# Second adapter product (W2) reorganised: hT made stationary, result rows copied by ScalarE and turned back on TensorE through C2

A Trainium2 kernel in raw Bass, reviewed for correctness before it was run.

## The reference

~~~python
import numpy as np
import jax
import jax.numpy as jnp
def _softmax(x, axis=-1):
    return jax.nn.softmax(x, axis=axis)
def _gelu(x):
    return jax.nn.gelu(x, approximate=True)
def _silu(x):
    return jax.nn.silu(x)
def _sigmoid(x):
    return jax.nn.sigmoid(x)
def _layernorm(x, axis=-1, eps=1e-05):
    m = jnp.mean(x, axis=axis, keepdims=True)
    v = jnp.var(x, axis=axis, keepdims=True)
    return (x - m) / jnp.sqrt(v + eps)
def _scatter_add(tgt, idx, src, axis=0):
    return tgt.at[idx].add(src)
def _segment_sum(src, seg, n):
    return jax.ops.segment_sum(src, seg, n)
kernel_name = 'mk_cond_resid_d4_seqx_r2_f6d737'
def setup_inputs(seed: int=0):
    np.random.seed(seed)
    _w = jnp.asarray
    def _rec_inputs():
        import jax
        import jax.numpy as jnp
        _rk = jax.random.key(seed)
        x = 4.136e-05 + 0.9999 * jax.random.normal(jax.random.fold_in(_rk, 1), (8, 512, 512), jnp.float32)
        _lenS = 512 - jax.random.randint(jax.random.fold_in(_rk, 7), (8,), 0, max(1, 512 // 4) + 1, jnp.int32)
        _lenS2 = 512 - jax.random.randint(jax.random.fold_in(_rk, 8), (8,), 0, max(1, 512 // 4) + 1, jnp.int32)
        cond_1024 = -0.00608245 + 1.00131 * jax.random.normal(jax.random.fold_in(_rk, 11), (8, 512), jnp.float32)
        return (x, cond_1024)
    x, cond_1024 = _rec_inputs()
    def _L0_cond_setup():
        import jax, jax.numpy as jnp
        import numpy as np
        B, T, D_IN, V_IN, E = (64, 128, 512, 512, 512)
        key = jax.random.key(seed)
        ks = jax.random.split(key, 16)
        s = 0.01
        return {'video': jax.random.normal(ks[0], (B, V_IN), jnp.float32), 'seq': jax.random.normal(ks[1], (B, T, D_IN), jnp.float32), 'W_z': jax.random.normal(ks[2], (D_IN, E), jnp.float32) * s, 'U_z': jax.random.normal(ks[3], (E, E), jnp.float32) * s, 'C_z': jax.random.normal(ks[4], (V_IN, E), jnp.float32) * s, 'b_z': jnp.zeros((E,), jnp.float32), 'W_r': jax.random.normal(ks[5], (D_IN, E), jnp.float32) * s, 'U_r': jax.random.normal(ks[6], (E, E), jnp.float32) * s, 'C_r': jax.random.normal(ks[7], (V_IN, E), jnp.float32) * s, 'b_r': jnp.zeros((E,), jnp.float32), 'W': jax.random.normal(ks[8], (D_IN, E), jnp.float32) * s, 'U': jax.random.normal(ks[9], (E, E), jnp.float32) * s, 'C': jax.random.normal(ks[10], (V_IN, E), jnp.float32) * s, 'b': jnp.zeros((E,), jnp.float32)}
    _L0_cond_all = _L0_cond_setup()
    _L0_cond_in = {k: v for k, v in _L0_cond_all.items() if k in ('W_z', 'U_z', 'C_z', 'b_z', 'W_r', 'U_r', 'C_r', 'b_r', 'W', 'U', 'C', 'b')}
    del _L0_cond_all
    def _L1_cond_setup():
        import jax, jax.numpy as jnp
        import numpy as np
        key = jax.random.key(seed)
        ks = jax.random.split(key, 8)
        B, L, D, N, K = (4, 2048, 512, 64, 4)
        return {'x': jax.random.normal(ks[0], (B, L, D), dtype=jnp.float32), 'conv_w': jax.random.normal(ks[1], (K, 1, D), dtype=jnp.float32) * 0.1, 'conv_b': jnp.zeros((D,), dtype=jnp.float32), 'Wp': jax.random.normal(ks[2], (D, 2 * N), dtype=jnp.float32) * (1.0 / np.sqrt(D)), 'bp': jnp.zeros((2 * N,), dtype=jnp.float32), 'Ws': jax.random.normal(ks[3], (D, N), dtype=jnp.float32) * (1.0 / np.sqrt(D)), 'bs': jnp.zeros((N,), dtype=jnp.float32), 'A_log': jax.random.normal(ks[4], (N,), dtype=jnp.float32) * 0.02, 'dt_log': jax.random.normal(ks[5], (N,), dtype=jnp.float32) * 0.02, 'Wo': jax.random.normal(ks[6], (N, D), dtype=jnp.float32) * (1.0 / np.sqrt(N)), 'bo': jnp.zeros((D,), dtype=jnp.float32)}
    _L1_cond_all = _L1_cond_setup()
    _L1_cond_in = {k: v for k, v in _L1_cond_all.items() if k in ('conv_b', 'Wp', 'bp', 'Ws', 'bs', 'A_log', 'dt_log', 'Wo', 'bo')}
    del _L1_cond_all
    def _L2_cond_setup():
        import jax, jax.numpy as jnp
        import numpy as np
        LATENT = 512
        key = jax.random.key(seed)
        k1, k2, k3, k4 = jax.random.split(key, 4)
        B, T, D = (64, 256, LATENT)
        h_t = jax.random.normal(k1, (B, D), dtype=jnp.float32)
        z = jax.random.normal(k2, (B, T, D), dtype=jnp.float32)
        bound = 1.0 / np.sqrt(2 * D)
        W = jax.random.uniform(k3, (D, 2 * D), minval=-bound, maxval=bound, dtype=jnp.float32)
        b = jax.random.uniform(k4, (D,), minval=-bound, maxval=bound, dtype=jnp.float32)
        alpha = jnp.full((D,), 0.1, dtype=jnp.float32)
        return {'h_t': h_t, 'z': z, 'W': W, 'b': b, 'alpha': alpha}
    _L2_cond_all = _L2_cond_setup()
    _L2_cond_in = {k: v for k, v in _L2_cond_all.items() if k in ('W', 'b', 'alpha')}
    del _L2_cond_all
    def _L3_cond_setup():
        import jax, jax.numpy as jnp
        import numpy as np
        RANK = 8
        LN_EPS = 1e-05
        key = jax.random.key(seed)
        ks = jax.random.split(key, 8)
        B, T, D = (16, 512, 512)
        A = 512
        I = 512
        OUT = D * RANK * 4
        s = 0.02
        return {'x': jax.random.normal(ks[0], (B, T, D), jnp.float32), 'ada_emb': jax.random.normal(ks[1], (B, A), jnp.float32), 'base_up': jax.random.normal(ks[2], (D, D), jnp.float32) * s, 'base_down': jax.random.normal(ks[3], (D, D), jnp.float32) * s, 'ln_gamma': jnp.ones((A,), jnp.float32), 'ln_beta': jnp.zeros((A,), jnp.float32), 'W1': jax.random.normal(ks[4], (A, I), jnp.float32) / np.sqrt(A), 'bias1': jnp.zeros((I,), jnp.float32), 'W2': jax.random.normal(ks[5], (I, OUT), jnp.float32) / np.sqrt(I), 'bias2': jnp.zeros((OUT,), jnp.float32)}
    _L3_cond_all = _L3_cond_setup()
    _L3_cond_in = {k: v for k, v in _L3_cond_all.items() if k in ('base_up', 'base_down', 'ln_gamma', 'ln_beta', 'W1', 'bias1', 'W2', 'bias2')}
    del _L3_cond_all
    return {'x': x, 'cond_1024': cond_1024, 'L0_cond_W_z': _L0_cond_in['W_z'], 'L0_cond_U_z': _L0_cond_in['U_z'], 'L0_cond_C_z': _L0_cond_in['C_z'], 'L0_cond_b_z': _L0_cond_in['b_z'], 'L0_cond_W_r': _L0_cond_in['W_r'], 'L0_cond_U_r': _L0_cond_in['U_r'], 'L0_cond_C_r': _L0_cond_in['C_r'], 'L0_cond_b_r': _L0_cond_in['b_r'], 'L0_cond_W': _L0_cond_in['W'], 'L0_cond_U': _L0_cond_in['U'], 'L0_cond_C': _L0_cond_in['C'], 'L0_cond_b': _L0_cond_in['b'], 'L1_cond_conv_b': _L1_cond_in['conv_b'], 'L1_cond_Wp': _L1_cond_in['Wp'], 'L1_cond_bp': _L1_cond_in['bp'], 'L1_cond_Ws': _L1_cond_in['Ws'], 'L1_cond_bs': _L1_cond_in['bs'], 'L1_cond_A_log': _L1_cond_in['A_log'], 'L1_cond_dt_log': _L1_cond_in['dt_log'], 'L1_cond_Wo': _L1_cond_in['Wo'], 'L1_cond_bo': _L1_cond_in['bo'], 'L2_cond_W': _L2_cond_in['W'], 'L2_cond_b': _L2_cond_in['b'], 'L2_cond_alpha': _L2_cond_in['alpha'], 'L3_cond_base_up': _L3_cond_in['base_up'], 'L3_cond_base_down': _L3_cond_in['base_down'], 'L3_cond_ln_gamma': _L3_cond_in['ln_gamma'], 'L3_cond_ln_beta': _L3_cond_in['ln_beta'], 'L3_cond_W1': _L3_cond_in['W1'], 'L3_cond_bias1': _L3_cond_in['bias1'], 'L3_cond_W2': _L3_cond_in['W2'], 'L3_cond_bias2': _L3_cond_in['bias2']}
def reference(x, cond_1024, L0_cond_W_z, L0_cond_U_z, L0_cond_C_z, L0_cond_b_z, L0_cond_W_r, L0_cond_U_r, L0_cond_C_r, L0_cond_b_r, L0_cond_W, L0_cond_U, L0_cond_C, L0_cond_b, L1_cond_conv_b, L1_cond_Wp, L1_cond_bp, L1_cond_Ws, L1_cond_bs, L1_cond_A_log, L1_cond_dt_log, L1_cond_Wo, L1_cond_bo, L2_cond_W, L2_cond_b, L2_cond_alpha, L3_cond_base_up, L3_cond_base_down, L3_cond_ln_gamma, L3_cond_ln_beta, L3_cond_W1, L3_cond_bias1, L3_cond_W2, L3_cond_bias2):
    import jax
    import jax.numpy as jnp
    def _L0_cond_ref(video, seq, W_z, U_z, C_z, b_z, W_r, U_r, C_r, b_r, W, U, C, b):
        import jax, jax.numpy as jnp
        import numpy as np
        B, T, D_IN, V_IN, E = (64, 128, 512, 512, 512)
        vz = video @ C_z + b_z
        vr = video @ C_r + b_r
        vh = video @ C + b
        xz = jnp.einsum('btd,de->bte', seq, W_z)
        xr = jnp.einsum('btd,de->bte', seq, W_r)
        xh = jnp.einsum('btd,de->bte', seq, W)
        def step(h, xs):
            xzt, xrt, xht = xs
            z = jax.nn.sigmoid(xzt + h @ U_z + vz)
            r = jax.nn.sigmoid(xrt + h @ U_r + vr)
            hh = jnp.tanh(xht + r * h @ U + vh)
            h_new = (1.0 - z) * h + z * hh
            return (h_new, h_new)
        h0 = jnp.zeros((seq.shape[0], U.shape[0]), seq.dtype)
        xs = (jnp.swapaxes(xz, 0, 1), jnp.swapaxes(xr, 0, 1), jnp.swapaxes(xh, 0, 1))
        _, out_t = jax.lax.scan(step, h0, xs)
        return jnp.swapaxes(out_t, 0, 1)
    def _L1_cond_ref(x, conv_w, conv_b, Wp, bp, Ws, bs, A_log, dt_log, Wo, bo):
        import jax, jax.numpy as jnp
        import numpy as np
        B, L, D = x.shape
        K = conv_w.shape[0]
        N = Ws.shape[1]
        x_pad = jnp.pad(x, ((0, 0), (K - 1, 0), (0, 0)))
        conv = conv_b + sum((x_pad[:, k:k + L, :] * conv_w[k, 0] for k in range(K)))
        proj = conv @ Wp + bp
        B_t = jax.nn.softplus(proj[..., :N])
        C_t = jnp.tanh(proj[..., N:])
        u = x @ Ws + bs
        A = -jax.nn.softplus(A_log)
        dt = jax.nn.softplus(dt_log)
        decay = 1.0 + dt * A
        def step(state, inputs):
            u_t, b_t, c_t = inputs
            state = decay * state + dt * b_t * u_t
            return (state, c_t * state)
        init = jnp.zeros((B, N), dtype=x.dtype)
        xs = tuple((jnp.swapaxes(a, 0, 1) for a in (u, B_t, C_t)))
        _, ys = jax.lax.scan(step, init, xs, unroll=4)
        y = jnp.swapaxes(ys, 0, 1)
        return y @ Wo + bo
    def _L2_cond_ref(h_t, z, W, b, alpha):
        import jax, jax.numpy as jnp
        import numpy as np
        LATENT = 512
        D = h_t.shape[-1]
        Wh = W[:, :D]
        Wz = W[:, D:]
        leak = 1.0 - alpha
        def step(h, z_t):
            gate = jax.nn.sigmoid(h @ Wh.T + z_t @ Wz.T + b)
            h_new = jnp.tanh(h * leak + gate * z_t)
            return (h_new, h_new)
        _, hs = jax.lax.scan(step, h_t, jnp.swapaxes(z, 0, 1))
        return jnp.swapaxes(hs, 0, 1)
    def _L3_cond_ref(x, ada_emb, base_up, base_down, ln_gamma, ln_beta, W1, bias1, W2, bias2):
        import jax, jax.numpy as jnp
        import numpy as np
        RANK = 8
        LN_EPS = 1e-05
        B, T, D = x.shape
        R = RANK
        mu = jnp.mean(ada_emb, axis=-1, keepdims=True)
        var = jnp.mean(jnp.square(ada_emb - mu), axis=-1, keepdims=True)
        c = (ada_emb - mu) / jnp.sqrt(var + LN_EPS) * ln_gamma + ln_beta
        h = jax.nn.gelu(c @ W1 + bias1, approximate=False)
        w = h @ W2 + bias2
        a1, b1, a2, b2 = [t.reshape(B, D, R) for t in jnp.split(w, 4, axis=-1)]
        u = jnp.einsum('btd,bdr->btr', x, a2)
        mid = jnp.einsum('btd,dl->btl', x, base_down) + jnp.einsum('btr,blr->btl', u, b2)
        mid = jax.nn.gelu(mid, approximate=False)
        v = jnp.einsum('blr,btl->btr', b1, mid)
        out = jnp.einsum('btl,kl->btk', mid, base_up) + jnp.einsum('bkr,btr->btk', a1, v)
        return x + out
    x = x + _L0_cond_ref(cond_1024, x, L0_cond_W_z, L0_cond_U_z, L0_cond_C_z, L0_cond_b_z, L0_cond_W_r, L0_cond_U_r, L0_cond_C_r, L0_cond_b_r, L0_cond_W, L0_cond_U, L0_cond_C, L0_cond_b)
    x = x + _L1_cond_ref(x, cond_1024[:, None, :], L1_cond_conv_b, L1_cond_Wp, L1_cond_bp, L1_cond_Ws, L1_cond_bs, L1_cond_A_log, L1_cond_dt_log, L1_cond_Wo, L1_cond_bo)
    x = x + _L2_cond_ref(cond_1024, x, L2_cond_W, L2_cond_b, L2_cond_alpha)
    x = x + _L3_cond_ref(x, cond_1024, L3_cond_base_up, L3_cond_base_down, L3_cond_ln_gamma, L3_cond_ln_beta, L3_cond_W1, L3_cond_bias1, L3_cond_W2, L3_cond_bias2)
    return x
_drawn_inputs = setup_inputs
def setup_inputs(seed=0):
    import zlib
    import numpy as np
    out = dict(_drawn_inputs(seed))
    spreads = {'L0_cond_b_z': (0.0, 0.8),
     'L0_cond_b_r': (0.0, 2.0),
     'L0_cond_b': (0.0, 0.1),
     'L1_cond_conv_b': (0.0, 0.1),
     'L1_cond_bp': (0.0, 0.1),
     'L1_cond_bs': (0.0, 0.1),
     'L1_cond_bo': (0.0, 0.1),
     'L2_cond_alpha': (0.10000000149011612, 0.6),
     'L3_cond_ln_gamma': (1.0, 0.2),
     'L3_cond_ln_beta': (0.0, 0.1),
     'L3_cond_bias1': (0.0, 0.1),
     'L3_cond_bias2': (0.0, 0.1)}
    factors = {'L0_cond_U_z': 8.0,
     'L0_cond_C_z': 2.82,
     'L0_cond_W_r': 32.289,
     'L0_cond_U_r': 200.0,
     'L0_cond_C_r': 43.074,
     'L1_cond_A_log': 6.424,
     'L1_cond_dt_log': 4.698,
     'L2_cond_b': 41.971,
     'L3_cond_base_up': 3.816,
     'L3_cond_base_down': 3.698}
    for name, (base, spread) in spreads.items():
        noise = np.random.default_rng([zlib.crc32(name.encode()), seed]).standard_normal(out[name].shape)
        drawn = base * np.exp(spread * noise) if base else spread * noise
        out[name] = jnp.asarray(drawn.astype(out[name].dtype))
    for name, factor in factors.items():
        out[name] = (out[name] * factor).astype(out[name].dtype)
    return out
~~~

## The kernel before

This version passed the check below.

Parts that the change does not touch are left out, as marked.

~~~python
import concourse.bass as bass
from concourse import mybir
from contextlib import ExitStack
B, T, E, P = 8, 512, 512, 128
KT = E // P
STEPS = 16
TOK = STEPS * B
CHUNKS = T // STEPS
TAPS = B
HIST = (TAPS - 1) * B
N1 = 64
RANK = 8
LR = RANK * B
PIECES = 4 * RANK
SLOTS = 4
PARTS = 3
GR, GZ, GH, GG = range(4)
(V_BZ, V_BR, V_B, V_CONVB, V_BO, V_L2B, V_ALPHA, V_GAMMA, V_BETA, V_BIAS1) = range(10)
V_BIAS2 = 10 * KT
V_COND = V_BIAS2 + PIECES * KT
V_ALL = V_COND + KT * B
(S_BPB, S_BPC, S_BS, S_ALOG, S_DTLOG) = range(5)
LN_EPS = 1e-5
SERIES = 7
K_SOFT = 6 + SERIES
K_L1 = K_SOFT + 5
K_F = 2
def four_layer_kernel(nc, x_in, w_stage, w2_in, w_proj, vecs_in, cond_in, wp_in, ws_in, wo_in, small_in, out):
    fp32, bf16 = mybir.dt.float32, mybir.dt.bfloat16
    ALU, ACT, AX = mybir.AluOpType, mybir.ActivationFunctionType, mybir.AxisListType
    with ExitStack() as ctx:
        def sb(name, shape, dt=fp32):
            return ctx.enter_context(nc.sbuf_tensor(name, shape, dt))
        def bank(name):
            return ctx.enter_context(nc.psum_tensor(name, [P, 512], fp32))
        def sem(name):
            return ctx.enter_context(nc.semaphore(name))
        U = sb("U", [P, 4, PARTS, KT, E], bf16)
        PW = sb("PW", [P, 6, KT, E])
        W_R, W_Z, W_H, W_G, W_DOWN, W_UP = range(6)
        WP = sb("WP", [P, KT, 2 * N1])
        WS = sb("WS", [P, KT, N1])
        WO = sb("WO", [N1, E])
        stage = sb("stage", [P, SLOTS, KT, E])
        vecs = sb("vecs", [P, V_ALL])
        small = sb("small", [N1, 5])
        identf = sb("identf", [P, P])
        identb = sb("identb", [P, P], bf16)
        batchmask = sb("batchmask", [LR, B])
        vbias = sb("vbias", [P, 3, KT, B])
        leak = sb("leak", [P, KT])
        zeros = sb("zeros", [P, KT])
        dec_dt = sb("dec_dt", [N1, 2])
        decmask = sb("decmask", [N1, B, STEPS])
        sp2 = sb("sp2", [N1, 6, 2])
        lns = sb("lns", [B, 4])
        cT = sb("cT", [P, KT, B])
        cTg = sb("cTg", [P, KT, B])
        hpre = sb("hpre", [P, KT, B])
        hT = sb("hT", [P, KT, B])
        lowrank = sb("lowrank", [P, PIECES, KT, B])
        A2 = sb("A2", [P, KT, RANK, B])
        B1 = sb("B1", [P, KT, RANK, B])
        A1B2 = sb("A1B2", [P, 2, KT, RANK, B])
        A1T = sb("A1T", [LR, E])
        B2T = sb("B2T", [LR, E])
        HS = sb("HS", [P, PARTS, KT, B])
        RH = sb("RH", [P, PARTS, KT, B])
        HG = sb("HG", [P, PARTS, KT, B])
        SR, SZ, SH, SG = (sb(n, [P, KT, B]) for n in ("SR", "SZ", "SH", "SG"))
        RT, ZT, HT, GT = (sb(n, [P, KT, B]) for n in ("RT", "ZT", "HT", "GT"))
        ZC, ZH, HL, ZX, GX, GP = (sb(n, [P, KT, B]) for n in ("ZC", "ZH", "HL", "ZX", "GX", "GP"))
        X = sb("X", [P, 2, KT, TOK])
        X1 = sb("X1", [P, 2, KT, HIST + TOK])
        F = sb("F", [P, 4, PARTS, KT, TOK])
        CONV = sb("CONV", [P, KT, TOK])
        CM = sb("CM", [P, 2, TOK])
        X2 = sb("X2", [P, KT, TOK])
        X3 = sb("X3", [P, KT, TOK])
        MT = sb("MT", [P, KT, TOK])
        OUTB = sb("OUTB", [P, KT, TOK])
# ... lines 82 to 84 left out
        VV = sb("VV", [N1, B, STEPS])
        YS = sb("YS", [N1, B, STEPS])
        UM = sb("UM", [LR, TOK])
        VM = sb("VM", [LR, TOK])
        A = [bank("A0"), bank("A1")]
        Z, G = bank("Z"), bank("G")
        C0, C1, C2, C3 = (bank(f"C{i}") for i in range(4))
        ident_set = sem("ident_set")
        vecs_loaded = sem("vecs_loaded")
# ... lines 94 to 97 left out
        idents = sem("idents")
        hi_done = sem("hi_done")
        rem_done = sem("rem_done")
        mid_done3 = sem("mid_done3")
        split_done = sem("split_done")
        cond_prod_done = sem("cond_prod_done")
        ln_var = sem("ln_var")
        ln_root = sem("ln_root")
        ln_ready = sem("ln_ready")
        ct_prod_done = sem("ct_prod_done")
        ct_ready = sem("ct_ready")
        h_prod_done = sem("h_prod_done")
        h_pre_ready = sem("h_pre_ready")
        ht_ready = sem("ht_ready")
        w2_done = sem("w2_done")
        lr_evac = sem("lr_evac")
        pro_chain = sem("pro_chain")
        lr_packed = sem("lr_packed")
        lrt_done = sem("lrt_done")
        lrt_evac = sem("lrt_evac")
        pro_abs = sem("pro_abs")
        pro_sig = sem("pro_sig")
        preR_done = [sem(f"preR_done{j}") for j in range(2)]
        preH_done = [sem(f"preH_done{j}") for j in range(2)]
        preZ_done = sem("preZ_done")
        preG_done = sem("preG_done")
        sumR_done = [sem(f"sumR_done{j}") for j in range(2)]
        sumH_done = [sem(f"sumH_done{j}") for j in range(2)]
        sumZ_done = sem("sumZ_done")
        sumG_done = sem("sumG_done")
        r_ready = [sem(f"r_ready{j}") for j in range(2)]
# ... lines 129 to 166 left out
        F_R = sem("F_R")
        F_Z = sem("F_Z")
        F_H = sem("F_H")
        projG_done = sem("projG_done")
        F_G = sem("F_G")
# ... lines 172 to 180 left out
        vb_ready = sem("vb_ready")
        piece_in = [sem(f"piece_in{n}") for n in range(SLOTS)]
        w_proj_in = [sem(f"w_proj_in{n}") for n in range(6)]
        x_loaded = [sem(f"x_loaded{n}") for n in range(2)]
# ... lines 185 to 197 left out
        HALVES = ((0, slice(0, 2)), (1, slice(2, 4)))
# ... lines 199 to 202 left out
        def mask_tok():
            return batchmask[:, :].unsqueeze(1).to_broadcast([LR, STEPS, B])
        def on(i, first, last):
            return not isinstance(i, int) or first <= i <= last
        def at(i, n):
            return isinstance(i, int) and i == n
# ... lines 209 to 212 left out
        def l0_chunks(i):
            return min(i + 1, CHUNKS) if isinstance(i, int) else i + 1
        def w2_on(i): return isinstance(i, int) and i < 2
        HEAD = 4
        LAST = CHUNKS + 2
# ... lines 218 to 227 left out
        def _(sp):
            for n in range(SLOTS):
                sp.dma_start(stage[:, n, :, :], w_stage[n]).then_inc(piece_in[n], 16)
            for n in range(SLOTS, 2 * SLOTS):
                if n - SLOTS < 3:
                    sp.wait_ge(cond_prod_done, n - SLOTS + 1)
                else:
                    sp.wait_ge(split_done, 1)
                sp.dma_start(stage[:, n % SLOTS, :, :], w_stage[n]).then_inc(piece_in[n % SLOTS], 16)
            def load_w2(p, slot):
                sp.dma_start(stage[:, slot, :, :].rearrange("p k n -> p (k n)"), w2_in[bass.ds(p, 1), :, :].rearrange("a p n -> p (a n)")).then_inc(piece_in[slot], 16)
            sp.dma_start(X[:, 1, :, :], x_in[1]).then_inc(x_loaded[1], 16)
            for p in range(SLOTS):
# ... lines 241 to 245 left out
            with sp.Fori(1, 4) as q:
                for j in range(SLOTS):
                    sp.wait_ge(w2_done, 4 * q + j - 3)
                    load_w2(4 * q + j, j)
            sp.wait_ge(x1_added, STEPS + 1)
            sp.dma_start(X[:, 0, :, :], x_in[2]).then_inc(x_loaded[0], 16)
            with sp.Fori(4, 8) as q:
                for j in range(SLOTS):
                    sp.wait_ge(w2_done, 4 * q + j - 3)
                    load_w2(4 * q + j, j)
            def iteration(i, par):
# ... lines 257 to 277 left out
        def _(pool):
            pool.memset(identf[:, :], 0.0).then_inc(ident_set, 1)
            pool.memset(identb[:, :], 0.0).then_inc(ident_set, 1)
            pool.wait_ge(ident_set, 2)
            for m in (identf, identb):
                pool.affine_select(out=m[:, :], in_=m[:, :], compare_op=ALU.not_equal, fill=1.0, base=0,
                                   pattern=[[-1, P]], channel_multiplier=1).then_inc(idents, 1)
            pool.memset(X1[:, 0, :, 0:HIST], 0.0).then_inc(x1_added, 1)
            pool.memset(zeros[:, :], 0.0).then_inc(x3_added, 1)
            def step(i, par, t, khalf, tap):
                step0, step2 = STEPS * i + t, STEPS * (i - 2) + t
                if conv_on(i):
# ... lines 290 to 306 left out
            def iteration(i, par):
# ... lines 308 to 321 left out
                if l0_on(i) or l2_on(i):
                    if at(i, LAST):
                        return
                    for khalf in range(2):
                        with pool.Fori(0, TAPS) as tap:
                            step(i, par, TAPS * khalf + tap, khalf, tap)
            pool.wait_ge(vecs_loaded, 16)
            pool.wait_ge(x_loaded[0], 16)
# ... lines 330 to 339 left out
        def _(act):
# ... lines 341 to 355 left out
            for n, g in enumerate((GR, GZ, GH)):
                slot = (3, 0, 1)[n]
                act.wait_ge(piece_in[slot], 16 if n == 0 else 32)
                for k in range(KT):
                    act.activation(U[:, g, 0, k, :], stage[:, slot, k, :], ACT.Copy).then_inc(hi_done, 1)
                for k in range(KT):
                    act.wait_ge(rem_done, KT * n + k + 1)
                    act.activation(U[:, g, 1, k, :], stage[:, slot, k, :], ACT.Copy).then_inc(mid_done3, 1)
            act.wait_ge(piece_in[2], 32)
            for k in range(KT):
                act.activation(U[:, GG, 0, k, :], stage[:, 2, k, :], ACT.Copy).then_inc(hi_done, 1)
            for k in range(KT):
                act.wait_ge(rem_done, KT * 3 + k + 1)
                act.activation(U[:, GG, 1, k, :], stage[:, 2, k, :], ACT.Copy).then_inc(mid_done3, 1)
            act.wait_ge(h_pre_ready, 1)
            act.activation(hT[:, :, :], hpre[:, :, :], ACT.Gelu).then_inc(ht_ready, 1)
            act.preload_act_table_set("sigmoid_and_others")
            def step(i, t):
                now0 = act.snap(STEPS * i + t + 1) if l0_on(i) else None
                now2 = act.snap(STEPS * (i - 2) + t + 1) if l2_on(i) else None
                if l2_on(i):
                    act.activation(ZX[:, :, :], X2[:, :, bass.ds(t * B, B)], ACT.Copy).then_inc(zx_copied, 1)
                    act.wait_ge(sumG_done, now2)
                    act.activation(GT[:, :, :], SG[:, :, :], ACT.Sigmoid).then_inc(gate_ready, 1)
                    act.wait_ge(gp_ready, now2)
                    act.wait_ge(x3_added, now2)
                    act.activation(HG[:, 0, :, :], GP[:, :, :], ACT.Tanh).then_inc(hg_new, 1)
                if l0_on(i):
                    for j, ks in HALVES:
                        act.wait_ge(sumR_done[j], now0)
                        act.activation(RT[:, ks, :], SR[:, ks, :], ACT.Sigmoid).then_inc(r_ready[j], 1)
                    act.wait_ge(sumZ_done, now0)
                    act.activation(ZT[:, :, :], SZ[:, :, :], ACT.Sigmoid).then_inc(z_ready, 1)
                    for j, ks in HALVES:
                        act.wait_ge(sumH_done[j], now0)
                        act.activation(HT[:, ks, :], SH[:, ks, :], ACT.Tanh).then_inc(hh_ready[j], 1)
            def iteration(i, par):
                if l2_on(i):
                    act.wait_ge(l1_abs, i - 1)
                    act.activation(QS[:, :], AX1[:, :], ACT.Sigmoid).then_inc(l1_sig, 1)
                    act.wait_ge(l1_c, i - 1)
                    act.activation(CT[:, :], CL[:, :], ACT.Tanh).then_inc(l1_tanh, 1)
                if l3_on(i):
                    act.wait_ge(mid_done, i - 2)
                    act.activation(MT[:, :, :].rearrange("p k n -> p (k n)"), C2[:, :], ACT.Gelu).then_inc(mid_act, 1)
                    act.preload_act_table_set("sigmoid_and_others")
                if at(i, LAST):
                    return
                if l2_on(i):
                    act.wait_ge(x2_ready, i - 1)
                with act.Fori(0, STEPS // 8) as q:
                    for j in range(8):
                        step(i, 8 * q + j)
            wavefront(act, iteration)
        @block.vector
        def _(dve):
            dve.memset(HS[:, :, 0:2, :], 0.0).then_inc(h_ready[0], 1)
            dve.memset(HS[:, :, 2:4, :], 0.0).then_inc(h_ready[1], 1)
            dve.memset(YS[:, :, :], 0.0).then_inc(lr_evac, 1)
            dve.memset(decmask[:, :, :], 1.0).then_inc(lr_evac, 1)
            pro = Count(0)
            dve.wait_ge(lr_evac, 2)
            dve.memset(decmask[:, :, 0:1], 0.0).then_inc(pro_chain, 1)
            dve.wait_ge(pro_chain, pro.next())
            dve.wait_ge(cond_loaded, 16)
            dve.tensor_reduce(lns[:, 0:1], cond[:, :], AX.X, ALU.add).then_inc(pro_chain, 1)
            dve.wait_ge(pro_chain, pro.next())
            dve.tensor_scalar(lns[:, 1:2], lns[:, 0:1], 1.0 / E, None, ALU.mult).then_inc(pro_chain, 1)
# ... lines 424 to 482 left out
            dve.wait_ge(idents, 2)
            dve.tensor_reduce(batchmask[:, :], identf[0:LR, 0:LR].rearrange("p (r b) -> p b r", b=B), AX.X, ALU.add).then_inc(pro_chain, 1)
            dve.wait_ge(pro_chain, pro.next())
            dve.wait_ge(ct_prod_done, 1)
            dve.tensor_tensor(cTg[:, :, :], C2[:, 0:KT * B].rearrange("p (k b) -> p k b", b=B),
                              over_b(vec(V_GAMMA)), ALU.mult).then_inc(pro_chain, 1)
            dve.wait_ge(pro_chain, pro.next())
            dve.tensor_tensor(cT[:, :, :], cTg[:, :, :], over_b(vec(V_BETA)), ALU.add).then_inc(ct_ready, 1)
            def split_weights(n, g, slot):
                for k in range(KT):
                    dve.wait_ge(hi_done, KT * n + k + 1)
                    dve.tensor_tensor(stage[:, slot, k, :], stage[:, slot, k, :], U[:, g, 0, k, :], ALU.subtract).then_inc(rem_done, 1)
                for k in range(KT):
                    dve.wait_ge(mid_done3, KT * n + k + 1)
                    last = dve.tensor_tensor(U[:, g, 2, k, :], stage[:, slot, k, :], U[:, g, 1, k, :], ALU.subtract)
                last.then_inc(split_done, 1)
            split_weights(0, GR, 3)
            for g, v in ((GR, V_BR), (GZ, V_BZ), (GH, V_B)):
                dve.wait_ge(cond_prod_done, g + 1)
                bankg = (C0, C1, C3)[g]
                dve.tensor_tensor(vbias[:, g, :, :], bankg[:, 0:KT * B].rearrange("p (k b) -> p k b", b=B),
                                  over_b(vec(v)), ALU.add).then_inc(vb_ready, 1)
# ... lines 505 to 507 left out
            dve.wait_ge(h_prod_done, 1)
            dve.tensor_tensor(hpre[:, :, :], C2[:, 64:64 + KT * B].rearrange("p (k b) -> p k b", b=B),
                              over_b(vec(V_BIAS1)), ALU.add).then_inc(h_pre_ready, 1)
            def reduce_parts(dst, src, n):
# ... lines 512 to 525 left out
                ks = HALVES[j][1]
                dve.wait_ge(hh_ready[j], now0)
                dve.tensor_tensor(ZH[:, ks, :], ZT[:, ks, :], HT[:, ks, :], ALU.mult).then_inc(zh_done[j], 1)
            def next_h(j, now0):
                ks = HALVES[j][1]
                dve.wait_ge(zh_done[j], now0)
                dve.tensor_tensor(HS[:, 0, ks, :], ZH[:, ks, :], ZC[:, ks, :], ALU.subtract).then_inc(h_new[j], 1)
            def next_h_remainder(j, now0):
                ks = HALVES[j][1]
                dve.wait_ge(h_new[j], now0)
                dve.tensor_tensor(HS[:, 1, ks, :], HS[:, 0, ks, :], HSh[:, 0, ks, :, 1], ALU.subtract).then_inc(h_rem[j], 1)
            def next_h_last(j, now0):
                ks = HALVES[j][1]
                dve.wait_ge(h_rem[j], now0)
                dve.tensor_tensor(HS[:, 2, ks, :], HS[:, 1, ks, :], HSh[:, 1, ks, :, 1], ALU.subtract).then_inc(h_ready[j], 1)
            def step(i, t, j8):
                now0 = dve.snap(STEPS * i + t + 1) if l0_on(i) else None
                now2 = dve.snap(STEPS * (i - 2) + t + 1) if l2_on(i) else None
                if l2_on(i):
                    dve.wait_ge(preG_done, now2)
                    dve.wait_ge(zx_copied, now2)
                    reduce_parts(SG[:, :, :], G, KT).then_inc(sumG_done, 1)
                    dve.tensor_tensor(HL[:, :, :], HG[:, 0, :, :], over_b(leak[:, :]), ALU.mult).then_inc(hl_done, 1)
                    dve.wait_ge(gate_ready, now2)
                    dve.wait_ge(hl_done, now2)
                    dve.tensor_tensor(GX[:, :, :], GT[:, :, :], ZX[:, :, :], ALU.mult).then_inc(gx_done, 1)
                    dve.wait_ge(gx_done, now2)
                    dve.tensor_tensor(GP[:, :, :], GX[:, :, :], HL[:, :, :], ALU.add).then_inc(gp_ready, 1)
                if l0_on(i):
                    for j, ks in HALVES:
                        dve.wait_ge(preR_done[j], now0)
# ... lines 557 to 574 left out
                        dve.wait_ge(preH_done[j], now0)
                        if j == 0:
                            dve.wait_ge(x1_added, now0)
                            dve.wait_ge(zc_done, now0)
                        reduce_parts(SH[:, ks, :], A[j], 2).then_inc(sumH_done[j], 1)
                    z_candidate(0, now0)
                    next_h(0, now0)
                    z_candidate(1, now0)
                    next_h_remainder(0, now0)
                    next_h(1, now0)
                    next_h_last(0, now0)
                    next_h_remainder(1, now0)
                    next_h_last(1, now0)
                if w2_on(i):
                    piece = STEPS * i + t
                    dve.wait_ge(w2_done, piece + 1)
                    dve.tensor_tensor(lowrank[:, bass.ds(piece, 1), :, :].rearrange("p a k b -> p (a k) b"),
                                      (C0, C1)[j8 % 2][:, 0:KT * B].rearrange("p (k b) -> p k b", b=B),
                                      vecs[:, bass.ds(piece * KT + V_BIAS2, KT)].unsqueeze(2).to_broadcast([P, KT, B]),
                                      ALU.add).then_inc(lr_evac, 1)
            def split_inputs(g, psum, bias, chain, base, ready):
                dve.tensor_tensor(F[:, g, 0, :, :].rearrange("p m (t b) -> p m t b", b=B),
                                  psum[:, :].rearrange("p (m t b) -> p m t b", m=KT, b=B), bias, ALU.add).then_inc(chain, 1)
                dve.wait_ge(chain, base + 1)
                dve.tensor_tensor(F[:, g, 1, :, :], F[:, g, 0, :, :], Fh[:, g, 0, :, :, 1], ALU.subtract).then_inc(chain, 1)
                dve.wait_ge(chain, base + 2)
                dve.tensor_tensor(F[:, g, 2, :, :], F[:, g, 1, :, :], Fh[:, g, 1, :, :, 1], ALU.subtract).then_inc(ready, 1)
            def vb(g):
                return vbias[:, g, :, :].unsqueeze(2).to_broadcast([P, KT, STEPS, B])
            def iteration(i, par):
                if at(i, 2):
                    dve.wait_ge(lr_evac, PIECES + 2)
                    for n, dst in ((1, B1[:, :, :, :]), (2, A2[:, :, :, :]), (0, A1B2[:, 0, :, :, :]), (3, A1B2[:, 1, :, :, :])):
                        dve.tensor_copy(dst, lowrank[:, n * RANK:(n + 1) * RANK, :, :].rearrange("p r k b -> p k r b")).then_inc(lr_packed, 1)
                if l3_on(i):
                    dve.wait_ge(lr_u_done, i - 2)
                    dve.tensor_tensor(UM[:, :].rearrange("p (t b) -> p t b", b=B), C2[0:LR, 0:TOK].rearrange("p (t b) -> p t b", b=B),
                                      mask_tok(), ALU.mult).then_inc(u_masked, 1)
                if l2_on(i):
# ... lines 614 to 637 left out
                if l0_on(i):
                    for n, (g, psum) in enumerate(((GR, C0), (GZ, C1))):
                        dve.wait_ge((projR_done, projZ_done)[n], i + 1)
                        split_inputs(g, psum, vb(g), chain_f, 3 * K_F * i + K_F * n, (F_R, F_Z)[n])
# ... lines 642 to 644 left out
                if l2_on(i):
                    dve.wait_ge(wo_done, i - 1)
                    dve.wait_ge(x2_init, i - 1)
                    dve.tensor_tensor(X2[:, :, :].rearrange("p k n -> p (k n)"), C0[:, :], X2[:, :, :].rearrange("p k n -> p (k n)"),
                                      ALU.add).then_inc(x2_ready, 1)
                if l3_on(i):
                    dve.wait_ge(v_done, i - 2)
                    dve.tensor_tensor(VM[:, :].rearrange("p (t b) -> p t b", b=B), C1[0:LR, 0:TOK].rearrange("p (t b) -> p t b", b=B),
                                      mask_tok(), ALU.mult).then_inc(v_masked, 1)
                if l2_on(i):
                    dve.wait_ge(projG_done, i - 1)
                    split_inputs(GG, C0, over_tok(vec(V_L2B)).rearrange("p m (t b) -> p m t b", b=B), chain_fg, K_F * (i - 2), F_G)
                if l3_on(i):
                    dve.wait_ge(out_done, i - 2)
                    if on(i, 4, LAST):
                        dve.wait_ge(stored, 16 * (i - 3))
                    dve.scalar_tensor_tensor(OUTB[:, :, :].rearrange("p k n -> p (k n)"), X3[:, :, :].rearrange("p k n -> p (k n)"), 2.0,
                                             C2[:, :], ALU.mult, ALU.add).then_inc(out_ready, 1)
                if at(i, 2):
                    for n, dst in ((0, A1T), (1, B2T)):
                        dve.wait_ge(lrt_done, n + 1)
                        dve.tensor_copy(dst[:, :], (Z, G)[n][0:LR, :]).then_inc(lrt_evac, 1)
                if at(i, LAST):
                    return
                with dve.Fori(0, STEPS // 8) as q:
                    for j in range(8):
                        step(i, 8 * q + j, j)
            wavefront(dve, iteration)
        @block.tensor
        def _(pe):
            def project(dst, weights, moving, start=True, stop=True, tiles=range(KT)):
                for m in tiles:
                    for k in range(KT):
                        last = pe.matmul(dst(m), weights(k, m), moving(k), start=start and m == 0 and k == 0,
                                         stop=stop and k == KT - 1, skip_group_check=True)
                return last
            def tile(t, m):
                return t[:, m * P:(m + 1) * P]
            pe.wait_ge(idents, 2)
            pe.wait_ge(ln_ready, 1)
            for k in range(KT):
                last = pe.matmul(C2[:, k * B:(k + 1) * B], cn[:, k * P:(k + 1) * P], identf[0:B, 0:B], start=k == 0, stop=True,
                                 skip_group_check=True)
            last.then_inc(ct_prod_done, 1)
            pe.wait_ge(vecs_loaded, 16)
            for g in range(3):
                pe.wait_ge(piece_in[g], 16)
                bankg = (C0, C1, C3)[g]
                project(lambda m: bankg[:, m * B:(m + 1) * B], lambda k, m: tile(stage[:, g, k, :], m),
                        lambda k: condT[:, k, :]).then_inc(cond_prod_done, 1)
            def hidden():
                pe.wait_ge(ct_ready, 1)
                pe.wait_ge(piece_in[3], 32)
                project(lambda m: C2[:, 64 + m * B:64 + (m + 1) * B], lambda k, m: tile(stage[:, 3, k, :], m),
                        lambda k: cT[:, k, :], ).then_inc(h_prod_done, 1)
            def product(g, moving, banks, inject_t, ready=None, now=None, prepare=None):
                for kh in range(2):
                    if kh == 1 and ready is not None:
                        pe.wait_ge(ready, now)
                    for psum, ms, done in banks:
                        for m in ms:
                            for k in (2 * kh, 2 * kh + 1):
                                for u in range(PARTS):
                                    at_col = (m - ms[0]) * PARTS * B
                                    last = pe.matmul(psum[:, at_col:at_col + PARTS * B], U[:, g, u, k, m * P:(m + 1) * P],
                                                     moving[:, :, k, :, 1], start=m == ms[0] and k == 0 and u == 0,
                                                     stop=k == KT - 1 and u == PARTS - 1, skip_group_check=True)
                        if kh == 1:
                            last.then_inc(done, 1)
                    if kh == 0:
                        for psum, ms, done in banks:
                            rhs = Fh[:, g, :, ms[0]:ms[-1] + 1, bass.ds(inject_t * B, B), 1].rearrange("p g m b -> p m g b")
                            pe.matmul(psum[:, 0:len(ms) * PARTS * B], identb[:, :], rhs, start=False, stop=False,
                                      skip_group_check=True)
                        if prepare is not None:
                            prepare()
            halves_r = ((A[0], (0, 1), preR_done[0]), (A[1], (2, 3), preR_done[1]))
            halves_h = ((A[0], (0, 1), preH_done[0]), (A[1], (2, 3), preH_done[1]))
            whole_z, whole_g = ((Z, (0, 1, 2, 3), preZ_done),), ((G, (0, 1, 2, 3), preG_done),)
            def step(i, t, j4, quarter):
                now = [None]
                def snap_now():
                    now[0] = pe.snap(STEPS * i + t + 1)
                if l2_on(i):
                    pe.wait_ge(hg_ready, STEPS * (i - 2) + t + 1)
                    product(GG, HGh, whole_g, t, prepare=snap_now if l0_on(i) else None)
                elif l0_on(i):
                    snap_now()
                if l0_on(i):
                    pe.wait_ge(h_ready[0], now[0])
                    product(GR, HSh, halves_r, t, h_ready[1], now[0])
                    product(GZ, HSh, whole_z, t)
                    pe.wait_ge(rh_ready[0], now[0])
                    product(GH, RHh, halves_h, t, rh_ready[1], now[0])
                if w2_on(i):
                    piece = STEPS * i + t
                    pe.wait_ge(piece_in[j4], 16 * (4 * i + 3) + 16 * quarter)
                    pe.wait_ge(lr_evac, piece + 1)
                    project(lambda m: (C0, C1)[j4 % 2][:, m * B:(m + 1) * B], lambda k, m: tile(stage[:, j4, k, :], m),
                            lambda k: hT[:, k, :]).then_inc(w2_done, 1)
            def iteration(i, par):
                if at(i, 2):
                    pe.wait_ge(lr_packed, 4)
                    for n in range(2):
                        for k in range(KT):
                            last = pe.matmul((Z, G)[n][0:LR, k * P:(k + 1) * P], A1B2[:, n, k, :, :].rearrange("p r b -> p (r b)"),
                                             identf[:, :], start=k == 0, stop=True, skip_group_check=True)
                        last.then_inc(lrt_done, 1)
                if l2_on(i):
                    pe.wait_ge(conv_added, (STEPS + 1) * (i - 1))
                    if at(i, 2):
                        pe.wait_ge(l1w_in, 48)
                    pe.wait_ge(F_H, l0_chunks(i - 1))
                    for n in range(3):
                        for k in range(KT):
                            if n < 2:
                                lhsT, rhs = WP[:, k, n * N1:(n + 1) * N1], CONV[:, k, :]
                            else:
                                lhsT, rhs = WS[:, k, :], X1[:, par, k, HIST:HIST + TOK]
                            last = pe.matmul(C3[0:N1, n * TOK:(n + 1) * TOK], lhsT, rhs, start=n == 0 and k == 0, stop=k == KT - 1,
                                             skip_group_check=True)
                    last.then_inc(l1_proj_done, 1)
                if l3_on(i):
                    pe.wait_ge(x3_added, STEPS * (i - 2) + 1)
                    if on(i, 4, LAST):
                        pe.wait_ge(out_ready, i - 3)
                    for k in range(KT):
                        last = pe.matmul(C2[0:LR, 0:TOK], A2[:, k, :, :].rearrange("p r b -> p (r b)"), X3[:, k, :],
                                         start=k == 0, stop=k == KT - 1, skip_group_check=True)
                    last.then_inc(lr_u_done, 1)
                if l0_on(i):
                    pe.wait_ge(x_loaded[par], x_count(i, par))
                    if w2_on(i):
                        pe.wait_ge(w_proj_in[0], 16)
                        pe.wait_ge(lr_evac, STEPS * i + 2)
                        pe.wait_ge(vb_ready, 3)
                    if isinstance(i, int) and i in (2, 3):
                        pe.wait_ge(lr_evac, PIECES + 2)
                    if on(i, 3, LAST):
                        pe.wait_ge(F_G, i - 2)
                    project(lambda m: tile(C0, m), lambda k, m: tile(PW[:, W_R, k, :], m), lambda k: X[:, par, k, :]).then_inc(projR_done, 1)
                    if at(i, 0):
                        pe.wait_ge(w_proj_in[1], 16)
                    if on(i, 4, LAST):
                        pe.wait_ge(v_masked, i - 3)
                    project(lambda m: tile(C1, m), lambda k, m: tile(PW[:, W_Z, k, :], m), lambda k: X[:, par, k, :]).then_inc(projZ_done, 1)
                if l3_on(i):
                    if at(i, 3):
                        pe.wait_ge(w_proj_in[4], 16)
                        pe.wait_ge(lrt_evac, 2)
                    pe.wait_ge(u_masked, i - 2)
                    project(lambda m: tile(C2, m), lambda k, m: tile(PW[:, W_DOWN, k, :], m), lambda k: X3[:, k, :], stop=False)
                    for m in range(KT):
                        last = pe.matmul(tile(C2, m), B2T[:, m * P:(m + 1) * P], UM[:, :], start=False, stop=True, skip_group_check=True)
                    last.then_inc(mid_done, 1)
                if l0_on(i):
                    if at(i, 0):
                        pe.wait_ge(w_proj_in[2], 16)
                    if on(i, 2, LAST):
                        pe.wait_ge(l1_evac, i - 1)
                    project(lambda m: tile(C3, m), lambda k, m: tile(PW[:, W_H, k, :], m), lambda k: X[:, par, k, :]).then_inc(projH_done, 1)
                if l2_on(i):
                    pe.wait_ge(F_R, l0_chunks(i))
# ... lines 808 to 810 left out
                    for m in range(KT):
                        last = pe.matmul(tile(C0, m), WO[:, m * P:(m + 1) * P], YT[:, :], start=m == 0, stop=True, skip_group_check=True)
                    last.then_inc(wo_done, 1)
                if l3_on(i):
                    pe.wait_ge(F_Z, l0_chunks(i))
                    pe.wait_ge(mid_act, i - 2)
                    for k in range(KT):
                        last = pe.matmul(C1[0:LR, 0:TOK], B1[:, k, :, :].rearrange("p r b -> p (r b)"), MT[:, k, :],
                                         start=k == 0, stop=k == KT - 1, skip_group_check=True)
                    last.then_inc(v_done, 1)
                    if at(i, 3):
                        pe.wait_ge(w_proj_in[5], 16)
                    project(lambda m: tile(C2, m), lambda k, m: tile(PW[:, W_UP, k, :], m), lambda k: MT[:, k, :], stop=False,
                            tiles=(0, 1))
                if l2_on(i):
                    if at(i, 2):
                        pe.wait_ge(w_proj_in[3], 16)
                    pe.wait_ge(x2_ready, i - 1)
                    project(lambda m: tile(C0, m), lambda k, m: tile(PW[:, W_G, k, :], m), lambda k: X2[:, k, :]).then_inc(projG_done, 1)
                if l3_on(i):
                    project(lambda m: tile(C2, m), lambda k, m: tile(PW[:, W_UP, k, :], m), lambda k: MT[:, k, :], stop=False,
                            tiles=(2, 3))
                if l3_on(i):
                    pe.wait_ge(v_masked, i - 2)
                    for m in range(KT):
# ... lines 836 to 839 left out
                        if m == KT - 1 and l2_on(i):
                            pe.wait_ge(F_G, i - 1)
                        last = pe.matmul(tile(C2, m), A1T[:, m * P:(m + 1) * P], VM[:, :], start=False, stop=True, skip_group_check=True)
                    last.then_inc(out_done, 1)
                if at(i, LAST):
                    return
# ... lines 846 to 858 left out
                with pe.Fori(0, STEPS // 4) as q:
                    for j in range(4):
                        step(i, 4 * q + j, j, q)
            def x_count(i, par):
                return 8 * (i - par) + 16
            wavefront(pe, iteration)
_OUT = (CHUNKS, P, KT, TOK)
def kernel(**inputs):
# ... lines 867 to 892 left out
    for name, v in laid.items():
        v = _np.ascontiguousarray(v)
        arrays[name + "_dram"] = v
        args.append(nc.dram_tensor(name + "_dram", v.shape, _mybir.dt.from_np(v.dtype), kind="ExternalInput").ap())
    args.append(nc.dram_tensor("out_dram", _OUT, _mybir.dt.float32, kind="ExternalOutput").ap())
# ... lines 898 to 902 left out
~~~

## The change

The 32 pieces of `h @ W2` were computed with each `stage` tile as the stationary operand and eight moving columns, which takes sixteen small fp32 matmuls per piece. This version makes `hT` stationary and streams the 512-wide weight rows, so a piece takes four matmuls that leave an [8, 512] result in C0 or C1. ScalarE copies the rows to `w2rows`, four identity matmuls turn them into C2 in the old layout, and VectorE adds bias2 into `lowrank` as before. The product sits between the GZ and GH products, where TensorE otherwise waits for `rh_ready`.

~~~diff
--- before.py
+++ after.py
@@ -58,8 +58,9 @@
         cTg = sb("cTg", [P, KT, B])
         hpre = sb("hpre", [P, KT, B])
         hT = sb("hT", [P, KT, B])
         lowrank = sb("lowrank", [P, PIECES, KT, B])
+        w2rows = sb("w2rows", [B, E])
         A2 = sb("A2", [P, KT, RANK, B])
         B1 = sb("B1", [P, KT, RANK, B])
         A1B2 = sb("A1B2", [P, 2, KT, RANK, B])
         A1T = sb("A1T", [LR, E])
@@ -109,8 +110,10 @@
         h_prod_done = sem("h_prod_done")
         h_pre_ready = sem("h_pre_ready")
         ht_ready = sem("ht_ready")
         w2_done = sem("w2_done")
+        w2_rows_copied = sem("w2_rows_copied")
+        w2_turned = sem("w2_turned")
         lr_evac = sem("lr_evac")
         pro_chain = sem("pro_chain")
         lr_packed = sem("lr_packed")
         lrt_done = sem("lrt_done")
@@ -369,9 +372,9 @@
                 act.activation(U[:, GG, 1, k, :], stage[:, 2, k, :], ACT.Copy).then_inc(mid_done3, 1)
             act.wait_ge(h_pre_ready, 1)
             act.activation(hT[:, :, :], hpre[:, :, :], ACT.Gelu).then_inc(ht_ready, 1)
             act.preload_act_table_set("sigmoid_and_others")
-            def step(i, t):
+            def step(i, t, j8):
                 now0 = act.snap(STEPS * i + t + 1) if l0_on(i) else None
                 now2 = act.snap(STEPS * (i - 2) + t + 1) if l2_on(i) else None
                 if l2_on(i):
                     act.activation(ZX[:, :, :], X2[:, :, bass.ds(t * B, B)], ACT.Copy).then_inc(zx_copied, 1)
@@ -385,8 +388,11 @@
                         act.wait_ge(sumR_done[j], now0)
                         act.activation(RT[:, ks, :], SR[:, ks, :], ACT.Sigmoid).then_inc(r_ready[j], 1)
                     act.wait_ge(sumZ_done, now0)
                     act.activation(ZT[:, :, :], SZ[:, :, :], ACT.Sigmoid).then_inc(z_ready, 1)
+                    if w2_on(i):
+                        act.wait_ge(w2_done, now0)
+                        act.activation(w2rows[:, :], (C0, C1)[j8 % 2][0:B, :], ACT.Copy).then_inc(w2_rows_copied, 1)
                     for j, ks in HALVES:
                         act.wait_ge(sumH_done[j], now0)
                         act.activation(HT[:, ks, :], SH[:, ks, :], ACT.Tanh).then_inc(hh_ready[j], 1)
             def iteration(i, par):
@@ -404,9 +410,9 @@
                 if l2_on(i):
                     act.wait_ge(x2_ready, i - 1)
                 with act.Fori(0, STEPS // 8) as q:
                     for j in range(8):
-                        step(i, 8 * q + j)
+                        step(i, 8 * q + j, j)
             wavefront(act, iteration)
         @block.vector
         def _(dve):
             dve.memset(HS[:, :, 0:2, :], 0.0).then_inc(h_ready[0], 1)
@@ -537,9 +543,9 @@
             def next_h_last(j, now0):
                 ks = HALVES[j][1]
                 dve.wait_ge(h_rem[j], now0)
                 dve.tensor_tensor(HS[:, 2, ks, :], HS[:, 1, ks, :], HSh[:, 1, ks, :, 1], ALU.subtract).then_inc(h_ready[j], 1)
-            def step(i, t, j8):
+            def step(i, t):
                 now0 = dve.snap(STEPS * i + t + 1) if l0_on(i) else None
                 now2 = dve.snap(STEPS * (i - 2) + t + 1) if l2_on(i) else None
                 if l2_on(i):
                     dve.wait_ge(preG_done, now2)
@@ -586,11 +592,11 @@
                     next_h_remainder(1, now0)
                     next_h_last(1, now0)
                 if w2_on(i):
                     piece = STEPS * i + t
-                    dve.wait_ge(w2_done, piece + 1)
+                    dve.wait_ge(w2_turned, now0)
                     dve.tensor_tensor(lowrank[:, bass.ds(piece, 1), :, :].rearrange("p a k b -> p (a k) b"),
-                                      (C0, C1)[j8 % 2][:, 0:KT * B].rearrange("p (k b) -> p k b", b=B),
+                                      C2[:, 0:KT * B].rearrange("p (k b) -> p k b", b=B),
                                       vecs[:, bass.ds(piece * KT + V_BIAS2, KT)].unsqueeze(2).to_broadcast([P, KT, B]),
                                       ALU.add).then_inc(lr_evac, 1)
             def split_inputs(g, psum, bias, chain, base, ready):
                 dve.tensor_tensor(F[:, g, 0, :, :].rearrange("p m (t b) -> p m t b", b=B),
@@ -667,9 +673,9 @@
                 if at(i, LAST):
                     return
                 with dve.Fori(0, STEPS // 8) as q:
                     for j in range(8):
-                        step(i, 8 * q + j, j)
+                        step(i, 8 * q + j)
             wavefront(dve, iteration)
         @block.tensor
         def _(pe):
             def project(dst, weights, moving, start=True, stop=True, tiles=range(KT)):
@@ -733,16 +739,23 @@
                 if l0_on(i):
                     pe.wait_ge(h_ready[0], now[0])
                     product(GR, HSh, halves_r, t, h_ready[1], now[0])
                     product(GZ, HSh, whole_z, t)
+                    if w2_on(i):
+                        pe.wait_ge(piece_in[j4], 16 * (4 * i + 3) + 16 * quarter)
+                        for k in range(KT):
+                            last = pe.matmul((C0, C1)[j4 % 2][0:B, :], hT[:, k, :], stage[:, j4, k, :],
+                                             start=k == 0, stop=k == KT - 1, skip_group_check=True)
+                        last.then_inc(w2_done, 1)
                     pe.wait_ge(rh_ready[0], now[0])
                     product(GH, RHh, halves_h, t, rh_ready[1], now[0])
-                if w2_on(i):
-                    piece = STEPS * i + t
-                    pe.wait_ge(piece_in[j4], 16 * (4 * i + 3) + 16 * quarter)
-                    pe.wait_ge(lr_evac, piece + 1)
-                    project(lambda m: (C0, C1)[j4 % 2][:, m * B:(m + 1) * B], lambda k, m: tile(stage[:, j4, k, :], m),
-                            lambda k: hT[:, k, :]).then_inc(w2_done, 1)
+                    if w2_on(i):
+                        pe.wait_ge(w2_rows_copied, now[0])
+                        pe.wait_ge(lr_evac, STEPS * i + t + 2)
+                        for m in range(KT):
+                            last = pe.matmul(C2[:, m * B:(m + 1) * B], w2rows[:, m * P:(m + 1) * P], identf[0:B, 0:B],
+                                             start=m == 0, stop=True, skip_group_check=True)
+                        last.then_inc(w2_turned, 1)
             def iteration(i, par):
                 if at(i, 2):
                     pe.wait_ge(lr_packed, 4)
                     for n in range(2):
~~~

## The check

The check is the build for the chip, then a run in the instruction-level simulator with its race detector on. The run must end, and the outputs must be finite and agree with the reference within bounds. The ways it can end:

A. it passes
B. a data race: two accesses to the same memory (SBUF, PSUM or DRAM) that nothing orders, a PSUM bank conflict among them
C. a semaphore race: a wait that different increments can meet, or an increment or clear that is not ordered with a wait and can change what the wait sees
D. deadlock or hang: instructions wait on each other for ever, whether the build finds the cycle, the simulator stops, or the run times out
E. NaN or inf turns up in an output or on the way
F. wrong values: finite, but they differ from the reference by more than the check allows
G. a read of memory that was never written or still holds another tile's data, or an access out of bounds
H. the build refuses the kernel: no space, an operand or instruction that the hardware rules do not allow, or a check of the builder such as low-precision accumulation
I. the chip stops the program with an error

## The review, before the run

**Layout.** The rows are sum_k `hT[:, k, :]`.T @ `stage[:, j4, k, :]`, giving [8, 512]. The turn `w2rows[:, m*P:(m+1)*P]`.T @ `identf[0:B, 0:B]` gives [128, 8] at `C2[:, m*B:(m+1)*B]`. That is the layout the old `project` left in C0/C1, so the VectorE add and its bias slice stay right. Turning by an fp32 identity is already done for `cn` and adds no new rounding concern.

**C0/C1.** TensorE selects with `j4 % 2` and ScalarE with `j8 % 2`. Since t is 4q+j or 8q+j, both equal the parity of t.
- ScalarE reads after `act.wait_ge(w2_done, now0)`, where now0 = 16i+t+1 and there is one increment per piece.
- TensorE waits `w2_rows_copied >= now[0]` in the same step, so the copy is finished before either bank is written again. This also covers the next chunk's projections.
- The first write of a chunk follows the F split's reads of C0/C1. GR and GZ inject F in the same step before the new matmuls. No F wait appears inside `step`, so those waits must precede the Fori.

**w2rows (one buffer).** ScalarE overwrites it in step t+1 only after `w2_done` reaches 16i+t+2. The matmul that raises it follows step t's four turns in TensorE program order, and matmuls complete in order. The SP reload of `stage` already relies on an increment on the last matmul in the same way.

**C2.**
- The turn waits `lr_evac >= 16i+t+2`. The two initial memsets count 2, so every earlier piece has been read out: piece 0 needs 2, piece 31 needs 33.
- VectorE reads after `w2_turned >= now0`.
- Earlier users are `cTg` and `hpre`. Any read of `hT` needs `ht_ready`, which follows the `hpre` read. No such wait is in `step`, so it precedes the loop.
- Layer 3 first uses C2 at i=3. At i=2 TensorE waits `lr_packed >= 4`, which VectorE raises only after `lr_evac` reaches 34.

**Accumulation bits.** `start=k == 0` clears quadrant 0 of the bank and the other three matmuls add. The turns clear once at m=0 and write disjoint columns. The next `project` into C0 clears all four quadrants.

**Deadlock.** Within step t:
- TensorE issues the W2 group before waiting on `rh_ready[0]`, and that group needs only `piece_in`.
- ScalarE needs sumR, sumZ and `w2_done`, and copies before it waits for sumH.
- TensorE waits for the copy only after GH.
- VectorE waits for `w2_turned` after the next h is complete.

No wait points backwards. SP reloads a slot on `w2_done >= 4q+j-3`, meaning the piece four earlier is done. The SP pause on `x1_added >= 17` comes after pieces 0–15 are queued, and chunk 0 needs no later piece.

**Semaphores.** The two new ones each have a single producer and gain one per piece. `lr_evac` still ends at 34.

**Operands.** The output is [8, 512] fp32, exactly one bank, and 512 moving columns are allowed for any dtype (the Trainium skill, "TensorE: Matmul & The Clock Gate"). ScalarE reads PSUM and writes SBUF legally, and `Copy` is already used in the same loop. Every byte read was written: all 512 columns of eight rows, and 32 columns on 128 partitions of C2.

**Least trusted place.** This is SBUF space. The visible tensors come to about 202,400 bytes per partition before the change, and `w2rows` adds 2,048. The Trainium skill ("SBUF — State Buffer") gives about 208 KiB usable, or 212,992 bytes. That leaves roughly 8.5 KB for the three hidden allocation lines. They appear to hold [64, 128] fp32 tiles of 512 bytes each, so a dozen fit. It would be tight only if `cond` and `cn` are separate tensors there.

Removing `j8` from the VectorE step is safe if the hidden middle of that step does not name it. The only visible use was the bank choice that is now gone.

A 85%, B 4%, C 1%, D 2%, E 0.5%, F 1.5%, G 1%, H 4.5%, I 0.5%.

Forecast: A

## The result

The version passed the check.

## Which parts matter

Each of these was run through the same check:

- the change without its part at lines 389 to 389 (from `for j, ks in HALVES:`) of the kernel before: deadlocked ("DeadlockException: Deadlock detected! / simulate(): machine quiescent with 10 timeline(s) still parked — deadlock: /   core 0 I-1149: parked on SemWait { wait: SyncWait { sync_type: semaphore, id: 136, ant_name: Some("sumR_done0"), wait_mode: sem_ge_reg, wait_value: None, wait_reg: Some("Activation_tmp_1146") }, receive_overhead_ns: 8 }")

## Why

The run with one part left out settles one link: the ScalarE copy, the hunk before `for j, ks in HALVES:`. In the code shown, that copy's `.then_inc(w2_rows_copied, 1)` is the only increment of `w2_rows_copied`.

TensorE's wait `pe.wait_ge(w2_rows_copied, now[0])` stands at the end of its step, after GR, GZ, the W2 group and GH. In chunk 0, step 0 it asks for 1. Without the copy the count stays at 0 and TensorE parks there.

Step 0's GR, GZ and GH come before that wait, so ScalarE can finish step 0. It then reaches `act.wait_ge(sumR_done[j], now0)` for step 1. That sum needs TensorE's GR of step 1, which lies behind the parked wait.

VectorE stands at `dve.wait_ge(w2_turned, now0)` at the end of step 0, also before step 1. ScalarE therefore waits for VectorE and TensorE, and TensorE waits for a copy that no instruction makes. The message names a ScalarE wait on `sumR_done0`, which fits. It prints neither the awaited value nor the other nine parked timelines, so the step number comes from the code.

**No cycle in the full version.** ScalarE copies after `ZT` and before it waits for `sumH_done`. TensorE issues the W2 group before `pe.wait_ge(rh_ready[0], now[0])` and asks for the copy only after GH. If the copy moved behind the `HT` tanh and the turn moved in front of GH, TensorE would wait for the copy, the copy for `sumH_done`, and that sum for GH. Not run.

**C2, now a single bank.** The old code alternated C0 and C1 and waited `pe.wait_ge(lr_evac, piece + 1)`, which allows one earlier piece to be still unread. All pieces now pass through C2, and the wait is `pe.wait_ge(lr_evac, STEPS * i + t + 2)`. Two memsets give 2, so piece 0 needs 2 and piece 31 needs 33, meaning that every earlier piece has been read. Keeping `+ 1` would drop the direct order between VectorE's last read and the next turn. Whether other waits would still cover it is not run.

**C0 and C1.** `act.wait_ge(w2_done, now0)` orders the write before the read. TensorE's wait on `w2_rows_copied` in the same step orders the read before any later write. The selectors `j4 % 2` and `j8 % 2` both equal the parity of t, so the two engines name the same bank.

**`w2rows`, one buffer.** The next copy needs the next `w2_done`. TensorE raises that after the four turns that read the buffer, in program order.

**Values.** The turn restores the old column layout `C2[:, m * B:(m + 1) * B]`, so VectorE's read shape and bias slice are unchanged. `start=k == 0` and `start=m == 0` each clear once per group.

**Loads.** Slots reload on `sp.wait_ge(w2_done, 4 * q + j - 3)`, one increment per piece as before. The `piece_in` value is unchanged. The wait now sits earlier in the step; in the SP code shown, the reload behind it needs only earlier pieces and, from piece 16 on, `x1_added` of chunk 0.

**Not settled.** The waits that keep C0 and C1 free before the first step are in omitted lines, and only the pass supports them. The SBUF total also rests on omitted lines; the build accepted it. No run removed the `lr_evac` wait, or the `w2_done` wait on its own, and no timing is shown.

## On a chip

The pass leaves open whether the new order saves time, and nothing shown measures it. The Trainium skill's "PSUM — Partial Sum Buffer" says that two engines meeting in one bank and quadrant raise an error and can corrupt data; the waits quoted above order the engines' accesses to C0, C1 and C2 from piece to piece, those for C0 and C1 before the first step are in omitted lines, and no run on a chip is shown.

## The review in hindsight

The review forecast a pass and was right. The deciding step was the walk through one step on every engine: "TensorE issues the W2 group before waiting on `rh_ready[0]`", ScalarE "copies before it waits for sumH", and "TensorE waits for the copy only after GH". The run without the copy deadlocks, which confirms that the copy is a necessary link in that chain.

The second strong step was the count for C2, "piece 0 needs 2, piece 31 needs 33". It shows why the wait moved from `+ 1` to `+ 2` when two alternating banks became one.

The place named as least trusted, SBUF space, turned out to fit. Its margin depended on omitted allocation lines, so the doubt was reasonable. The order of the F split and `ht_ready` before the loop was inferred from the absence of such waits in `step`. That inference also rested on omitted lines, and the pass agrees with it.

## What to carry to other kernels

When a product gains a hop through another engine, write one step for each engine in code order and check that every new wait's only producer stands before anything that depends on the waiter. The run without the copy shows that a missing producer can stop the machine, and that the printed wait, on `sumR_done0`, can lie on a different engine from the first blocked one. When two alternating banks become one, recount the reuse wait, initial increments included.
